# A change to a kernel

A Trainium2 kernel in raw Bass. Each change is traced through the code before it is run; then its result is given, and at the end why.

## The kernel

This version passes the check below.

~~~python
from contextlib import ExitStack
import numpy as np
import concourse.bass as bass
from concourse import mybir
ALU = mybir.AluOpType
ACT = mybir.ActivationFunctionType
F32 = mybir.dt.float32
F32R = mybir.dt.float32r
BF16 = mybir.dt.bfloat16
I32 = mybir.dt.int32
I16 = mybir.dt.int16
P = 128
B = 512
D = 128
F = 26
N = F + 1
NPAD = 32
RUN = 2
TILES = B // P
BANK = 512
H1, H2 = 512, 256
M1, M2 = H1 // P, H2 // P
ONEHOT_TABLES = [4, 10, 11, 0, 17, 19, 1, 20, 24, 5, 25, 3, 7, 8, 14]
VP = 125
CHUNKS = [8] * 3 + ([10] + [8] * 2) * 4
CH = max(CHUNKS)
SIZES = sorted(set(CHUNKS))
FIRST_COLUMN = {c: sum(x + 1 for x in SIZES if x < c) for c in SIZES}
ROW_COLUMNS = sum(c + 1 for c in SIZES)
UNITS = [[0], [1, 2], [3], [4, 5], [6], [7, 8], [9], [10, 11], [12], [13, 14]]
UNIT_OF = [u for u, members in enumerate(UNITS) for _ in members]
COMPARED = [CHUNKS[members[0]] - 1 for members in UNITS]
BEFORE_UNIT = [sum(COMPARED[:u]) for u in range(len(UNITS))]
UNIT_RING = 2
IDROW_RING = 3
SLOTS = max(CHUNKS[members[0]] * len(members) for members in UNITS)
assert sum(UNITS, []) == list(range(len(CHUNKS))) and all(len({CHUNKS[h] for h in m}) == 1 for m in UNITS)
LOW_BEFORE = []
_owed = []
for _u, _members in enumerate(UNITS):
    _end = COMPARED[_u]
    _places = {_c: [(h, half) for h in _owed] for half, _c in enumerate((3, 4))}
    for _c, half in ((4 if _u == 1 else _end, 0), (_end, 1)):
        _places[_c] = _places.get(_c, []) + [(_members[0], half)]
    LOW_BEFORE.append(_places)
    _owed = _members[1:]
LOW_AT_END = [(h, half) for h in _owed for half in range(2)]
VP_A = VP // 16 * 16
NOH = len(ONEHOT_TABLES)
TABLE_RING = 4
WORK_RING = 2
ROWS_RING = 2
COLUMNS = [[(0, B)]] * (NOH - 1) + [[(0, B // 2), (B // 2, B)]]
PIECES = NOH + 1
GATHERED = [f for f in range(F) if f not in ONEHOT_TABLES]
SOURCES = [f + 1 for f in GATHERED]
GROUP_SIZES = [4, 4, 3]
GROUP_STARTS = [sum(GROUP_SIZES[:i]) for i in range(len(GROUP_SIZES))]
GROUPS = [(t, SOURCES[i:i + k]) for t in range(TILES) for i, k in zip(GROUP_STARTS, GROUP_SIZES)]
assert sum(GROUP_SIZES) == len(SOURCES)
AFTER_LOOKUP = [[], [], [], [0], [1], [2], [3], [4], [5], [], [6], [7], [8], [9], []]
BETWEEN_PRODUCTS = [10, 11]
assert sum(AFTER_LOOKUP, []) + BETWEEN_PRODUCTS == list(range(len(GROUPS)))
GROUPS_UP_TO = [sum(t <= tile for t, _ in GROUPS) for tile in range(TILES)]
WARM_UP = 13
GATHERS_PER_LOOKUP = 3
GATHERS_AHEAD = 6
HIGH, LOW = PARTS = range(2)
def rounded(h, half):
    return h + 1 + (half if h == 0 else 1)
TRI = 3
TRIANGLE = []
_at = 0
for _i in range(0, N, TRI):
    TRIANGLE.append((_i, N - 1 - _i, _at))
    _at += TRI * (N - 1 - _i)
ZC = -(-_at // P)
ZUSED = _at
QUARTERS = 4
SPQ = NPAD // QUARTERS
def runs(features):
    out = []
    for slot, n in enumerate(features):
        if out and out[-1][1] + out[-1][2] == n:
            out[-1][2] += 1
        else:
            out.append([slot, n, 1])
    return out
def packed_w1(w1):
    first_row = [D + sum(N - 1 - a for a in range(i)) for i in range(N)]
    packed = np.zeros((ZC * P, H1), w1.dtype)
    for i, length, at in TRIANGLE:
        for u in range(TRI):
            left = N - 1 - (i + u)
            packed[at + u * length:at + u * length + left] = w1[first_row[i + u]:first_row[i + u] + left]
    chunks = list(packed.reshape(ZC, P, H1)) + [w1[0:D], w1[w1.shape[0] - D:]]
    return np.ascontiguousarray(np.stack(chunks, axis=1))
def build(nc, dense_by_column, ids, ids_by_table, tables, w1, w2, columns, identity, out):
    with ExitStack() as ctx:
        def sb(name, shape, dt):
            return ctx.enter_context(nc.sbuf_tensor(name, shape, dt))
        def sem(name):
            return ctx.enter_context(nc.semaphore(name))
        ident_sb = sb("ident_sb", [P, P], F32)
        row_id = sb("row_id", [P, ROW_COLUMNS], F32)
        distance = sb("distance", [VP, 2, B], F32)
        first_abs = sb("first_abs", [P, 1], F32)
        ident = ident_sb[:, :]
        zeros = sb("zeros", [P, BANK], BF16)
        ids_sb = sb("ids_sb", [P, TILES, F], I32)
        dense_sb = sb("dense_sb", [D, B], F32)
        rows_sb = sb("rows_sb", [P, ROWS_RING, len(GATHERED), D], F32)
        xt = sb("xt", [P, B // RUN, N, RUN], F32)
        table_sb = sb("table_sb", [P, TABLE_RING, CH * D], F32)
        parts_sb = [sb(f"part{i}_sb", [VP, WORK_RING, CH * D], F32R) for i in PARTS]
        idrow = sb("idrow", [P, IDROW_RING, 2, B], I16)
        onehot = sb("onehot", [VP, UNIT_RING, SLOTS, B], F32R)
        zz = table_sb[:, 0, 0:(N + 1) * NPAD].rearrange("p (m n) -> p m n", n=NPAD)
        z = table_sb[:, 1, 0:ZC * P]
        zt = table_sb[:, 1, ZC * P:3 * ZC * P].rearrange("p (t c b) -> p t c b", t=2, c=ZC)
        h1 = table_sb[:, 2, 0:2 * H1].rearrange("p (t m b) -> p t m b", t=2, m=M1)
        h2 = table_sb[:, 3, 0:TILES * H2].rearrange("p (t m b) -> p t m b", t=TILES, m=M2)
        w1_sb = sb("w1_sb", [P, ZC + 2, H1], F32)
        w1d = sb("w1d", [P, H1], F32)
        w2_sb = sb("w2_sb", [P, M1, H2], F32)
        columns_sb = sb("columns_sb", [P, M1 + 2 * M2], F32)
        b1_sb = columns_sb[:, 0:M1]
        b2_sb = columns_sb[:, M1:M1 + M2]
        w3_sb = columns_sb[:, M1 + M2:M1 + 2 * M2]
        y_sb = sb("y_sb", [P, P], F32)
        def bank(name, banks=1):
            return ctx.enter_context(nc.psum_tensor(name, [P, banks, BANK], F32))
        ps_a = bank("ps_a", 2)
        ps_rows = bank("ps_rows", 2)
        ps_gram = bank("ps_gram", 2)
        ps_z = bank("ps_z")
        ps_h2 = bank("ps_h2")
        SPB = NPAD // 2
        ids_landed = sem("ids_landed")
        ident_landed = sem("ident_landed")
        row_id_ready = sem("row_id_ready")
        dense_landed = sem("dense_landed")
        w1_landed = sem("w1_landed")
        layers_landed = sem("layers_landed")
        idrow_landed = [sem(f"idrow_landed{i}") for i in range(IDROW_RING)]
        table_landed = [sem(f"table_landed{i}") for i in range(TABLE_RING)]
        group_landed = [sem(f"group_landed{g}") for g in range(len(GROUPS))]
        zeros_ready = sem("zeros_ready")
        gram_zeroed = sem("gram_zeroed")
        w1d_summed = sem("w1d_summed")
        onehot_ready = sem("onehot_ready")
        last_onehot_ready = sem("last_onehot_ready")
        dense_copied = sem("dense_copied")
        distance_ready = sem("distance_ready")
        part_ready = [sem(f"part{i}_ready") for i in PARTS]
        lookup_done = sem("lookup_done")
        lookup_copied = sem("lookup_copied")
        group_turned = sem("group_turned")
        group_copied = sem("group_copied")
        gram_done = sem("gram_done")
        blocks_turned = sem("blocks_turned")
        triangle_packed = sem("triangle_packed")
        z_turned = sem("z_turned")
        z_copied = sem("z_copied")
        h1_done = sem("h1_done")
        h1_low_ready = sem("h1_low_ready")
        h1_high_ready = sem("h1_high_ready")
        h2_done = sem("h2_done")
        h2_ready = sem("h2_ready")
        y_done = sem("y_done")
        y_copied = sem("y_copied")
        stored = sem("stored")
        def unit_onehot(u, c):
            members = UNITS[u]
            chunks = CHUNKS[members[0]]
            slots = onehot[:, u % UNIT_RING, 0:len(members) * chunks, :]
            return slots.rearrange("p (i c) b -> p i c b", c=chunks)[:, :, c, :]
        def diagonal(i, length):
            flat, step = zz[:, :, :].rearrange("p m n -> p (m n)"), NPAD + 1
            first = i * step + 1
            return flat[:, first:first + TRI * step].rearrange("p (r l) -> p r l", r=TRI)[:, :, 0:length]
        def h1_block(t, m):
            banks = ps_rows if t % 2 else ps_a
            return banks[:, m // 2, (m % 2) * P:(m % 2 + 1) * P]
        def h2_block(t, m):
            return ps_a[:, m, 0:P] if t == TILES - 1 else ps_h2[:, 0, m * P:(m + 1) * P]
        def y_row(t):
            return ps_h2[NPAD * t:NPAD * t + 1, 0, H2:H2 + P]
        def load_ids(queue, u):
            first, n = UNITS[u][0], len(UNITS[u])
            queue.dma_start(idrow[:, u % IDROW_RING, 0:n, :], ids_by_table[:, first:first + n, :]) \
                 .then_inc(idrow_landed[u % IDROW_RING], 16)
        def load_first_table(queue, a, b):
            n = CHUNKS[0] * D
            rows = tables[ONEHOT_TABLES[0]].rearrange("(p c) d -> p (c d)", c=CHUNKS[0])
            queue.dma_start(table_sb[a:b, 0, 0:n], rows[a:b, :]).then_inc(table_landed[0], 16)
        block = ctx.enter_context(nc.Block())
        @block.sync
        def _(sp):
            def load_table(h):
                s, f = h % TABLE_RING, ONEHOT_TABLES[h]
                u = UNIT_OF[h]
                if h == UNITS[u][0]:
                    if u >= IDROW_RING:
                        sp.wait_ge(onehot_ready, BEFORE_UNIT[u - IDROW_RING] + COMPARED[u - IDROW_RING])
                        sp.wait_ge(distance_ready, u - IDROW_RING + 1)
                    load_ids(sp, u)
                if h >= TABLE_RING:
                    sp.wait_ge(part_ready[LOW], 2 * (h - TABLE_RING + 1))
                n = CHUNKS[h] * D
                rows = tables[f].rearrange("(p c) d -> p (c d)", c=CHUNKS[h])
                sp.dma_start(table_sb[0:VP_A, s, 0:n], rows[0:VP_A, :]).then_inc(table_landed[s], 16)
                sp.dma_start(table_sb[VP_A:VP, s, 0:n], rows[VP_A:VP, :]).then_inc(table_landed[s], 16)
            sp.dma_start(ids_sb[:, :, :], ids).then_inc(ids_landed, 16)
            load_first_table(sp, 0, VP_A)
            sp.wait_ge(idrow_landed[0], 16)
            for h in range(1, TABLE_RING):
                load_table(h)
            sp.dma_start(dense_sb[:, :], dense_by_column).then_inc(dense_landed, 16)
            sp.dma_start(ident_sb[:, :], identity).then_inc(ident_landed, 16)
            for h in range(TABLE_RING, NOH):
                load_table(h)
            sp.dma_start(w1_sb[:, :, :], w1).then_inc(w1_landed, 16)
            sp.dma_start(w2_sb[:, :, :], w2).then_inc(layers_landed, 16)
            sp.dma_start(columns_sb[:, :], columns).then_inc(layers_landed, 16)
            sp.wait_ge(y_copied, TILES)
            sp.dma_start(out.rearrange("(t p) o -> t (o p)", p=P), y_sb[0:P:NPAD, :]).then_inc(stored, 16)
            sp.wait_ge(stored, 16)
        @block.gpsimd
        def _(pool):
            for c in SIZES:
                first = FIRST_COLUMN[c]
                pool.iota(row_id[:, first:first + c], [[1, c]], base=0, channel_multiplier=c,
                          allow_small_or_imprecise_dtypes=True).then_inc(row_id_ready, 1)
                pool.iota(row_id[:, first + c:first + c + 1], [[1, 1]], base=1 - c, channel_multiplier=-c,
                          allow_small_or_imprecise_dtypes=True).then_inc(row_id_ready, 1)
            pool.wait_ge(ids_landed, 16)
            issued = 0
            for g, (t, features) in enumerate(GROUPS):
                if t >= ROWS_RING and t != GROUPS[g - 1][0]:
                    pool.wait_ge(group_turned, GROUPS_UP_TO[t - ROWS_RING])
                for n in features:
                    f = n - 1
                    if issued >= GATHERS_AHEAD and (issued - GATHERS_AHEAD) % GATHERS_PER_LOOKUP == 0:
                        pool.wait_ge(lookup_done, (issued - GATHERS_AHEAD) // GATHERS_PER_LOOKUP + 1)
                    issued += 1
                    pool.indirect_dma_start(
                        rows_sb[:, t % ROWS_RING, GATHERED.index(f), :], None, tables[f],
                        bass.IndirectOffsetOnAxis(ids_sb[:, t, f:f + 1], 0),
                    ).then_inc(group_landed[g], 16)
        @block.tensor
        def _(pe):
            def lookup(h, piece=0, quarters=range(4)):
                w, chunks, u = h % WORK_RING, CHUNKS[h], UNIT_OF[h]
                member = h - UNITS[u][0]
                a, b = COLUMNS[h][piece]
                if h + piece >= 2 and 0 in quarters:
                    pe.wait_ge(lookup_copied, h + piece - 1)
                for half in range(2):
                    for part in PARTS:
                        if 2 * half + part not in quarters:
                            continue
                        if part == HIGH:
                            pe.wait_ge(part_ready[HIGH], rounded(h, half))
                        else:
                            pe.wait_ge(part_ready[LOW], 2 * h + 1 + half)
                        for c in range(half * chunks // 2, (half + 1) * chunks // 2):
                            if part == HIGH and c < chunks - 1:
                                pe.wait_ge(onehot_ready, BEFORE_UNIT[u] + c + 1)
                            elif part == HIGH:
                                pe.wait_ge(last_onehot_ready, u + 1)
                            last = pe.matmul(ps_a[:, (h + piece) % 2, a:b], parts_sb[part][:, w, c * D:(c + 1) * D],
                                             unit_onehot(u, c)[:, member, a:b], start=(part == HIGH and c == 0),
                                             stop=(part == LOW and c == chunks - 1))
                if 3 in quarters:
                    last.then_inc(lookup_done, 1)
            def turn_group(g):
                t, features = GROUPS[g]
                if g >= 2:
                    pe.wait_ge(group_copied, g - 1)
                if g == 0:
                    pe.wait_ge(ident_landed, 16)
                pe.wait_ge(group_landed[g], 16 * len(features))
                for slot, n in enumerate(features):
                    last = pe.transpose(ps_rows[:, g % 2, slot * P:(slot + 1) * P],
                                        rows_sb[:, t % ROWS_RING, GATHERED.index(n - 1), :], ident)
                last.then_inc(group_turned, 1)
            def gram(t, quarter):
                half, first = divmod(quarter * SPQ, SPB)
                if quarter == 0:
                    pe.wait_ge(group_copied, GROUPS_UP_TO[t])
                    pe.wait_ge(lookup_copied, NOH + (t >= TILES // 2))
                    if t == 0:
                        pe.wait_ge(dense_copied, 1)
                        pe.wait_ge(gram_zeroed, 1)
                    else:
                        pe.wait_ge(blocks_turned, t)
                for s in range(first, first + SPQ):
                    for j in range(P // NPAD):
                        b = t * P + j * NPAD + half * SPB + s
                        x = xt[:, b // RUN, :, b % RUN]
                        last = pe.matmul(ps_gram[j * NPAD:j * NPAD + N, half, s * N:(s + 1) * N], x, x,
                                         start=True, stop=True)
                if quarter == QUARTERS - 1:
                    last.then_inc(gram_done, 1)
            def turn_z(t):
                pe.wait_ge(triangle_packed, t + 1)
                if t:
                    pe.wait_ge(z_copied, t)
                for c in range(ZC):
                    last = pe.transpose(ps_z[:, 0, c * P:(c + 1) * P], z[:, c * P:(c + 1) * P], ident)
                last.then_inc(z_turned, 1)
            def layer1_dense(t, k):
                if k == 0 and t == 0:
                    pe.wait_ge(w1d_summed, 1)
                    pe.wait_ge(lookup_copied, PIECES)
                elif k == 0 and t == 1:
                    pe.wait_ge(group_copied, len(GROUPS))
                elif t >= 2:
                    pe.wait_ge(h1_high_ready if k else h1_low_ready, t - 1)
                for m in range(2 * k, 2 * k + 2):
                    pe.matmul(h1_block(t, m), w1d[:, m * P:(m + 1) * P],
                              dense_sb[:, t * P:(t + 1) * P], start=(m % 2 == 0), stop=False, skip_group_check=True)
            def layer1_pairs(t, m):
                if m == 0:
                    if t == 0:
                        pe.wait_ge(w1_landed, 16)
                    pe.wait_ge(z_copied, t + 1)
                for c in range(ZC):
                    last = pe.matmul(h1_block(t, m), w1_sb[:, c, m * P:(m + 1) * P],
                                     zt[:, t % 2, c, :], start=False, stop=(c == ZC - 1), skip_group_check=True)
                if m % 2:
                    last.then_inc(h1_done, 1)
            def layer2(t, half):
                if half == 0:
                    pe.wait_ge(layers_landed, 32)
                    if t:
                        pe.wait_ge(h2_ready, M2 * t)
                pe.wait_ge(h1_high_ready if half else h1_low_ready, t + 1)
                for k in range(half * M1 // 2, (half + 1) * M1 // 2):
                    for m in range(M2):
                        last = pe.matmul(h2_block(t, m), w2_sb[:, k, m * P:(m + 1) * P], h1[:, t % 2, k, :],
                                         start=(k == 0 and m == 0), stop=(k == M1 - 1), skip_group_check=True)
                if half:
                    last.then_inc(h2_done, 1)
            def layer2_last():
                t = TILES - 1
                for half, ready in enumerate((h1_low_ready, h1_high_ready)):
                    pe.wait_ge(ready, t + 1)
                    for m in range(M2):
                        for k in range(half * M1 // 2, (half + 1) * M1 // 2):
                            last = pe.matmul(h2_block(t, m), w2_sb[:, k, m * P:(m + 1) * P], h1[:, t % 2, k, :],
                                             start=(k == 0), stop=(k == M1 - 1))
                        if half:
                            last.then_inc(h2_done, 1)
            def layer3(tiles):
                for k in range(M2):
                    if tiles[-1] == TILES - 1:
                        pe.wait_ge(h2_ready, M2 * (TILES - 1) + k + 1)
                    elif k == 0:
                        pe.wait_ge(h2_ready, M2 * (tiles[-1] + 1))
                    for t in tiles:
                        last = pe.matmul(y_row(t), w3_sb[:, k:k + 1], h2[:, t, k, :],
                                         start=(k == 0), stop=(k == M2 - 1))
                last.then_inc(y_done, 1)
            pe.wait_ge(zeros_ready, 1)
            for _ in range(WARM_UP):
                pe.matmul(ps_z[:, 0, :], zeros[:, 0:P], zeros[:, :], start=True, stop=True)
            for h in range(NOH):
                lookup(h)
                for g in AFTER_LOOKUP[h]:
                    turn_group(g)
            lookup(NOH - 1, 1, [0, 1])
            gram(0, 0)
            lookup(NOH - 1, 1, [2])
            gram(0, 1)
            lookup(NOH - 1, 1, [3])
            turn_group(BETWEEN_PRODUCTS[0])
            gram(0, 2)
            layer1_dense(0, 0)
            gram(0, 3)
            layer1_dense(0, 1)
            gram(1, 0)
            turn_group(BETWEEN_PRODUCTS[1])
            gram(1, 1)
            layer1_dense(1, 0)
            gram(1, 2)
            turn_z(0)
            gram(1, 3)
            layer1_dense(1, 1)
            for t in range(TILES - 2):
                for m in range(2):
                    layer1_pairs(t, m)
                gram(t + 2, 0)
                for m in range(2, M1):
                    layer1_pairs(t, m)
                gram(t + 2, 1)
                turn_z(t + 1)
                layer2(t, 0)
                gram(t + 2, 2)
                layer2(t, 1)
                for k in range(2):
                    layer1_dense(t + 2, k)
                gram(t + 2, 3)
            t = TILES - 2
            for m in range(M1):
                layer1_pairs(t, m)
            layer2(t, 0)
            turn_z(t + 1)
            layer2(t, 1)
            for m in range(M1):
                layer1_pairs(t + 1, m)
            layer3(range(TILES - 1))
            layer2_last()
            layer3([TILES - 1])
        @block.vector
        def _(dve):
            dve.memset(zeros[:, :], 0.0).then_inc(zeros_ready, 1)
            dve.memset(ps_gram[:, :, 0:SPB * N], 0.0).then_inc(gram_zeroed, 1)
            dve.wait_ge(row_id_ready, 2 * len(SIZES))
            def compare(u):
                members, w = UNITS[u], u % IDROW_RING
                n = len(members)
                dve.wait_ge(idrow_landed[w], 16 * (u // IDROW_RING + 1))
                if u >= UNIT_RING:
                    dve.wait_ge(lookup_done, UNITS[u - UNIT_RING][-1] + 1)
                first = FIRST_COLUMN[CHUNKS[members[0]]]
                for c in range(COMPARED[u]):
                    for h, half in LOW_BEFORE[u].get(c, []):
                        make_low(h, half)
                    dve.tensor_scalar(unit_onehot(u, c), idrow[0:VP, w, 0:n, :],
                                      row_id[0:VP, first + c:first + c + 1], None, ALU.is_equal).then_inc(onehot_ready, 1)
                for h, half in LOW_BEFORE[u].get(COMPARED[u], []):
                    make_low(h, half)
            def make_low(h, half):
                s, w, middle = h % TABLE_RING, h % WORK_RING, CHUNKS[h] // 2 * D
                columns = slice(middle, CHUNKS[h] * D) if half else slice(0, middle)
                dve.wait_ge(part_ready[HIGH], rounded(h, half))
                dve.tensor_tensor(parts_sb[LOW][:, w, columns], table_sb[0:VP, s, columns],
                                  parts_sb[HIGH][:, w, columns].bitcast(F32), ALU.subtract).then_inc(part_ready[LOW], 1)
            for u in range(len(UNITS)):
                compare(u)
            for h, half in LOW_AT_END:
                make_low(h, half)
            dve.wait_ge(part_ready[LOW], 2 * NOH)
            dve.memset(z[:, ZUSED:], 0.0)
            dve.wait_ge(w1_landed, 16)
            dve.tensor_tensor(w1d[:, :], w1_sb[:, ZC, :], w1_sb[:, ZC + 1, :], ALU.add).then_inc(w1d_summed, 1)
            def pack(t):
                dve.wait_ge(gram_done, t + 1)
                if t:
                    dve.wait_ge(triangle_packed, t)
                blocks = ps_gram[:, :, 0:SPB * N].rearrange("p k (s m) -> p m k s", m=N)
                dve.transpose(zz[:, 0:N, :], blocks).then_inc(blocks_turned, 1)
                dve.wait_ge(blocks_turned, t + 1)
                if t:
                    dve.wait_ge(z_turned, t)
                for i, length, at in TRIANGLE:
                    last = dve.tensor_copy(
                        z[:, at:at + TRI * length].rearrange("p (r l) -> p r l", r=TRI),
                        diagonal(i, length))
                last.then_inc(triangle_packed, 1)
            def relu1_high(t):
                dve.wait_ge(h1_done, 2 * (t + 1))
                if t == 0:
                    dve.wait_ge(layers_landed, 32)
                if t >= 2:
                    dve.wait_ge(h2_done, t - 1)
                for m in range(M1 // 2, M1):
                    last = dve.tensor_scalar(h1[:, t % 2, m, :], h1_block(t, m),
                                             b1_sb[:, m:m + 1], 0.0, ALU.add, ALU.max)
                last.then_inc(h1_high_ready, 1)
            for t in range(2):
                pack(t)
            for t in range(TILES):
                relu1_high(t)
                if t + 2 < TILES:
                    pack(t + 2)
        @block.scalar
        def _(act):
            def round_table(h):
                s, w = h % TABLE_RING, h % WORK_RING
                act.wait_ge(table_landed[s], 32 * (h // TABLE_RING + 1))
                if h >= WORK_RING:
                    act.wait_ge(lookup_done, h - WORK_RING + 1)
                n = CHUNKS[h] * D
                for first, end in ((0, n // 2), (n // 2, n)) if h == 0 else ((0, n),):
                    act.copy(parts_sb[HIGH][:, w, first:end], table_sb[0:VP, s, first:end]).then_inc(part_ready[HIGH], 1)
            def last_onehot(u):
                members, w = UNITS[u], u % IDROW_RING
                n, chunks = len(members), CHUNKS[members[0]]
                negated = FIRST_COLUMN[chunks] + chunks
                act.wait_ge(idrow_landed[w], 16 * (u // IDROW_RING + 1))
                if u:
                    act.wait_ge(last_onehot_ready, u)
                act.activation(distance[:, 0:n, :], idrow[0:VP, w, 0:n, :], ACT.Abs, bias=row_id[0:VP, negated:negated + 1]) \
                   .then_inc(distance_ready, 1)
                if u >= UNIT_RING:
                    act.wait_ge(lookup_done, UNITS[u - UNIT_RING][-1] + 1)
                act.wait_ge(distance_ready, u + 1)
                act.activation(unit_onehot(u, chunks - 1), distance[:, 0:n, :], ACT.Relu, bias=1.0, scale=-1.0) \
                   .then_inc(last_onehot_ready, 1)
            def copy_lookup(h, piece=0):
                act.wait_ge(lookup_done, h + piece + 1)
                a, b = COLUMNS[h][piece]
                act.copy(xt[:, a // RUN:b // RUN, ONEHOT_TABLES[h] + 1, :],
                         ps_a[:, (h + piece) % 2, a:b].rearrange("p (q r) -> p q r", r=RUN)).then_inc(lookup_copied, 1)
            def copy_group(g):
                t, features = GROUPS[g]
                act.wait_ge(group_turned, g + 1)
                for slot, n, count in runs(features):
                    last = act.copy(
                        xt[:, t * P // RUN:(t + 1) * P // RUN, n:n + count, :].rearrange("p q n r -> p n q r"),
                        ps_rows[:, g % 2, slot * P:(slot + count) * P].rearrange("p (n q r) -> p n q r", n=count, r=RUN))
                last.then_inc(group_copied, 1)
            def copy_z(t):
                act.wait_ge(z_turned, t + 1)
                if t >= 2:
                    act.wait_ge(h1_done, 2 * (t - 1))
                act.copy(zt[:, t % 2, :, :], ps_z[:, 0, 0:ZC * P].rearrange("p (c b) -> p c b", c=ZC)).then_inc(z_copied, 1)
            def relu1_low(t):
                act.wait_ge(h1_done, 2 * t + 1)
                if t == 0:
                    act.wait_ge(layers_landed, 32)
                if t >= 2:
                    act.wait_ge(h2_done, t - 1)
                for m in range(M1 // 2):
                    last = act.activation(h1[:, t % 2, m, :], h1_block(t, m), ACT.Relu, bias=b1_sb[:, m:m + 1])
                last.then_inc(h1_low_ready, 1)
            def relu2(t):
                for m in range(M2):
                    act.wait_ge(h2_done, t + 1 + (m if t == TILES - 1 else 0))
                    act.activation(h2[:, t, m, :], h2_block(t, m), ACT.Relu, bias=b2_sb[:, m:m + 1]) \
                       .then_inc(h2_ready, 1)
            def copy_y(t):
                act.wait_ge(y_done, 2 if t == TILES - 1 else 1)
                act.copy(y_sb[NPAD * t:NPAD * t + 1, :], y_row(t)).then_inc(y_copied, 1)
            load_ids(act, 0)
            load_first_table(act, VP_A, VP)
            act.wait_ge(zeros_ready, 1)
            act.activation(first_abs[:, :], zeros[:, 0:1], ACT.Abs)
            act.wait_ge(row_id_ready, 2 * len(SIZES))
            last_onehot(0)
            for h in range(WORK_RING):
                round_table(h)
            last_onehot(1)
            for h in range(NOH):
                copy_lookup(h)
                if h + WORK_RING < NOH:
                    round_table(h + WORK_RING)
                u = UNIT_OF[h]
                if h == UNITS[u][-1] and u + UNIT_RING < len(UNITS):
                    last_onehot(u + UNIT_RING)
                if h == WORK_RING:
                    act.wait_ge(dense_landed, 16)
                    act.copy(xt[:, :, 0, :], dense_sb[:, :].rearrange("p (q r) -> p q r", r=RUN)).then_inc(dense_copied, 1)
                for g in AFTER_LOOKUP[h]:
                    copy_group(g)
            copy_lookup(NOH - 1, 1)
            for g in BETWEEN_PRODUCTS:
                copy_group(g)
            copy_z(0)
            for t in range(TILES - 1):
                relu1_low(t)
                copy_z(t + 1)
                relu2(t)
            t = TILES - 1
            relu1_low(t)
            for done in range(TILES - 1):
                copy_y(done)
            relu2(t)
            copy_y(t)
_INPUTS = [f"tbl_{f}" for f in range(F)]
def kernel(**inputs):
    import concourse.bacc as bacc
    from concourse.bass_utils import run_bass_kernel_spmd
    nc = bacc.Bacc("TRN2", target_bir_lowering=False, num_devices=1)
    arrays = {name: np.ascontiguousarray(inputs[name]) for name in _INPUTS}
    arrays["dense_by_column"] = np.ascontiguousarray(np.asarray(inputs["r_dense_features"]).T)
    ids = np.asarray(inputs["ids"])
    by_table = ids.T[ONEHOT_TABLES].astype(np.int16)
    arrays["ids_by_table"] = np.ascontiguousarray(np.broadcast_to(by_table[None, :, :], (P, NOH, B)))
    arrays["ids"] = np.ascontiguousarray(ids.reshape(TILES, P, F).transpose(1, 0, 2))
    arrays["w1"] = packed_w1(np.asarray(inputs["W_top1"]))
    arrays["w2"] = np.ascontiguousarray(np.asarray(inputs["W_top2"]).reshape(M1, P, H2).transpose(1, 0, 2))
    b1, b2, w3 = (np.asarray(inputs[name]) for name in ("b_top1", "b_top2", "W_top3"))
    arrays["columns"] = np.ascontiguousarray(
        np.concatenate([b1.reshape(M1, P).T, b2.reshape(M2, P).T, w3.reshape(M2, P).T], axis=1))
    arrays["identity"] = np.eye(P, dtype=np.float32)
    a = {name: nc.dram_tensor(name, x.shape, mybir.dt.from_np(x.dtype), kind="ExternalInput").ap()
         for name, x in arrays.items()}
    out = nc.dram_tensor("y", (B, 1), F32, kind="ExternalOutput").ap()
    build(nc, a["dense_by_column"], a["ids"], a["ids_by_table"], [a[f"tbl_{f}"] for f in range(F)],
          a["w1"], a["w2"], a["columns"], a["identity"], out)
    result = run_bass_kernel_spmd(nc, [arrays], core_ids=[0])
    return result.results[0]["y"]
~~~

## The check

Each version is built for the chip and then run in the instruction-level simulator with its race detector on. The run must end, and the outputs must be finite and agree with the reference within bounds. A version can fail by a data race, a semaphore race, a deadlock, NaN or inf, wrong values, a read of memory that it has not written, or a refusal by the build. The simulator fills memory that was never written with NaN and refuses most reads of bytes that still belong to an earlier tile.

## Change 1, to the kernel above

~~~diff
--- before.py
+++ after.py
@@ -20,14 +20,14 @@
 BANK = 512
 H1, H2 = 512, 256
 M1, M2 = H1 // P, H2 // P
-ONEHOT_TABLES = [4, 10, 11, 0, 17, 19, 1, 20, 24, 5, 25, 3, 7, 8, 14]
+ONEHOT_TABLES = [4, 10, 11, 17, 19, 5, 20, 24, 25, 3, 8, 14]
 VP = 125
-CHUNKS = [8] * 3 + ([10] + [8] * 2) * 4
+CHUNKS = [8] * 5 + [10] + [8] * 6
 CH = max(CHUNKS)
 SIZES = sorted(set(CHUNKS))
 FIRST_COLUMN = {c: sum(x + 1 for x in SIZES if x < c) for c in SIZES}
 ROW_COLUMNS = sum(c + 1 for c in SIZES)
-UNITS = [[0], [1, 2], [3], [4, 5], [6], [7, 8], [9], [10, 11], [12], [13, 14]]
+UNITS = [[0], [1, 2], [3, 4], [5], [6, 7], [8, 9], [10, 11]]
 UNIT_OF = [u for u, members in enumerate(UNITS) for _ in members]
 COMPARED = [CHUNKS[members[0]] - 1 for members in UNITS]
 BEFORE_UNIT = [sum(COMPARED[:u]) for u in range(len(UNITS))]
@@ -53,18 +53,17 @@
 COLUMNS = [[(0, B)]] * (NOH - 1) + [[(0, B // 2), (B // 2, B)]]
 PIECES = NOH + 1
 GATHERED = [f for f in range(F) if f not in ONEHOT_TABLES]
-SOURCES = [f + 1 for f in GATHERED]
-GROUP_SIZES = [4, 4, 3]
+ORDER = [0] + [f + 1 for f in ONEHOT_TABLES] + [f + 1 for f in GATHERED]
+FIRST_GATHERED = 1 + NOH
+GROUP_SIZES = [4, 4, 4, 2]
 GROUP_STARTS = [sum(GROUP_SIZES[:i]) for i in range(len(GROUP_SIZES))]
-GROUPS = [(t, SOURCES[i:i + k]) for t in range(TILES) for i, k in zip(GROUP_STARTS, GROUP_SIZES)]
-assert sum(GROUP_SIZES) == len(SOURCES)
-AFTER_LOOKUP = [[], [], [], [0], [1], [2], [3], [4], [5], [], [6], [7], [8], [9], []]
-BETWEEN_PRODUCTS = [10, 11]
-assert sum(AFTER_LOOKUP, []) + BETWEEN_PRODUCTS == list(range(len(GROUPS)))
-GROUPS_UP_TO = [sum(t <= tile for t, _ in GROUPS) for tile in range(TILES)]
+GROUPS = [(t, i, k) for t in range(TILES) for i, k in zip(GROUP_STARTS, GROUP_SIZES)]
+assert sum(GROUP_SIZES) == len(GATHERED)
+AFTER_LOOKUP = [[], [], [0], [1], [], [2], [3], [4], [], [5], [6], [7]]
+LOOKED_UP_BESIDE = sum(len(gs) for gs in AFTER_LOOKUP)
+assert sum(AFTER_LOOKUP, []) == list(range(LOOKED_UP_BESIDE)) and len(AFTER_LOOKUP) == NOH
+GROUPS_UP_TO = [sum(t <= tile for t, _, _ in GROUPS) for tile in range(TILES)]
 WARM_UP = 13
-GATHERS_PER_LOOKUP = 3
-GATHERS_AHEAD = 6
 HIGH, LOW = PARTS = range(2)
 def rounded(h, half):
     return h + 1 + (half if h == 0 else 1)
@@ -78,21 +77,14 @@
 ZUSED = _at
 QUARTERS = 4
 SPQ = NPAD // QUARTERS
-def runs(features):
-    out = []
-    for slot, n in enumerate(features):
-        if out and out[-1][1] + out[-1][2] == n:
-            out[-1][2] += 1
-        else:
-            out.append([slot, n, 1])
-    return out
 def packed_w1(w1):
     first_row = [D + sum(N - 1 - a for a in range(i)) for i in range(N)]
     packed = np.zeros((ZC * P, H1), w1.dtype)
     for i, length, at in TRIANGLE:
         for u in range(TRI):
-            left = N - 1 - (i + u)
-            packed[at + u * length:at + u * length + left] = w1[first_row[i + u]:first_row[i + u] + left]
+            for k, other in enumerate(ORDER[i + u + 1:]):
+                low, high = sorted((ORDER[i + u], other))
+                packed[at + u * length + k] = w1[first_row[low] + high - low - 1]
     chunks = list(packed.reshape(ZC, P, H1)) + [w1[0:D], w1[w1.shape[0] - D:]]
     return np.ascontiguousarray(np.stack(chunks, axis=1))
 def build(nc, dense_by_column, ids, ids_by_table, tables, w1, w2, columns, identity, out):
@@ -180,10 +172,11 @@
             first = i * step + 1
             return flat[:, first:first + TRI * step].rearrange("p (r l) -> p r l", r=TRI)[:, :, 0:length]
         def h1_block(t, m):
-            banks = ps_rows if t % 2 else ps_a
-            return banks[:, m // 2, (m % 2) * P:(m % 2 + 1) * P]
+            return ps_a[:, t % 2, m * P:(m + 1) * P]
         def h2_block(t, m):
-            return ps_a[:, m, 0:P] if t == TILES - 1 else ps_h2[:, 0, m * P:(m + 1) * P]
+            if t == TILES - 1:
+                return (ps_rows if m else ps_a)[:, 0, 0:P]
+            return ps_h2[:, 0, m * P:(m + 1) * P]
         def y_row(t):
             return ps_h2[NPAD * t:NPAD * t + 1, 0, H2:H2 + P]
         def load_ids(queue, u):
@@ -235,17 +228,13 @@
                 pool.iota(row_id[:, first + c:first + c + 1], [[1, 1]], base=1 - c, channel_multiplier=-c,
                           allow_small_or_imprecise_dtypes=True).then_inc(row_id_ready, 1)
             pool.wait_ge(ids_landed, 16)
-            issued = 0
-            for g, (t, features) in enumerate(GROUPS):
-                if t >= ROWS_RING and t != GROUPS[g - 1][0]:
+            for g, (t, first, n) in enumerate(GROUPS):
+                if t >= ROWS_RING and first == 0:
                     pool.wait_ge(group_turned, GROUPS_UP_TO[t - ROWS_RING])
-                for n in features:
-                    f = n - 1
-                    if issued >= GATHERS_AHEAD and (issued - GATHERS_AHEAD) % GATHERS_PER_LOOKUP == 0:
-                        pool.wait_ge(lookup_done, (issued - GATHERS_AHEAD) // GATHERS_PER_LOOKUP + 1)
-                    issued += 1
+                for k in range(first, first + n):
+                    f = GATHERED[k]
                     pool.indirect_dma_start(
-                        rows_sb[:, t % ROWS_RING, GATHERED.index(f), :], None, tables[f],
+                        rows_sb[:, t % ROWS_RING, k, :], None, tables[f],
                         bass.IndirectOffsetOnAxis(ids_sb[:, t, f:f + 1], 0),
                     ).then_inc(group_landed[g], 16)
         @block.tensor
@@ -275,15 +264,15 @@
                 if 3 in quarters:
                     last.then_inc(lookup_done, 1)
             def turn_group(g):
-                t, features = GROUPS[g]
+                t, first, n = GROUPS[g]
                 if g >= 2:
                     pe.wait_ge(group_copied, g - 1)
                 if g == 0:
                     pe.wait_ge(ident_landed, 16)
-                pe.wait_ge(group_landed[g], 16 * len(features))
-                for slot, n in enumerate(features):
+                pe.wait_ge(group_landed[g], 16 * n)
+                for slot in range(n):
                     last = pe.transpose(ps_rows[:, g % 2, slot * P:(slot + 1) * P],
-                                        rows_sb[:, t % ROWS_RING, GATHERED.index(n - 1), :], ident)
+                                        rows_sb[:, t % ROWS_RING, first + slot, :], ident)
                 last.then_inc(group_turned, 1)
             def gram(t, quarter):
                 half, first = divmod(quarter * SPQ, SPB)
@@ -314,13 +303,11 @@
                 if k == 0 and t == 0:
                     pe.wait_ge(w1d_summed, 1)
                     pe.wait_ge(lookup_copied, PIECES)
-                elif k == 0 and t == 1:
-                    pe.wait_ge(group_copied, len(GROUPS))
                 elif t >= 2:
                     pe.wait_ge(h1_high_ready if k else h1_low_ready, t - 1)
                 for m in range(2 * k, 2 * k + 2):
                     pe.matmul(h1_block(t, m), w1d[:, m * P:(m + 1) * P],
-                              dense_sb[:, t * P:(t + 1) * P], start=(m % 2 == 0), stop=False, skip_group_check=True)
+                              dense_sb[:, t * P:(t + 1) * P], start=(m == 0), stop=False, skip_group_check=True)
             def layer1_pairs(t, m):
                 if m == 0:
                     if t == 0:
@@ -375,41 +362,58 @@
             lookup(NOH - 1, 1, [2])
             gram(0, 1)
             lookup(NOH - 1, 1, [3])
-            turn_group(BETWEEN_PRODUCTS[0])
+            turn_group(8)
             gram(0, 2)
             layer1_dense(0, 0)
             gram(0, 3)
             layer1_dense(0, 1)
+            turn_group(9)
             gram(1, 0)
-            turn_group(BETWEEN_PRODUCTS[1])
+            turn_group(10)
             gram(1, 1)
             layer1_dense(1, 0)
             gram(1, 2)
             turn_z(0)
             gram(1, 3)
             layer1_dense(1, 1)
-            for t in range(TILES - 2):
-                for m in range(2):
-                    layer1_pairs(t, m)
-                gram(t + 2, 0)
-                for m in range(2, M1):
-                    layer1_pairs(t, m)
-                gram(t + 2, 1)
-                turn_z(t + 1)
-                layer2(t, 0)
-                gram(t + 2, 2)
-                layer2(t, 1)
-                for k in range(2):
-                    layer1_dense(t + 2, k)
-                gram(t + 2, 3)
-            t = TILES - 2
+            turn_group(11)
+            layer1_pairs(0, 0)
+            layer1_pairs(0, 1)
+            gram(2, 0)
+            layer1_pairs(0, 2)
+            layer1_pairs(0, 3)
+            gram(2, 1)
+            turn_z(1)
+            layer2(0, 0)
+            gram(2, 2)
+            turn_group(12)
+            layer2(0, 1)
+            layer1_dense(2, 0)
+            layer1_dense(2, 1)
+            gram(2, 3)
+            layer1_pairs(1, 0)
+            layer1_pairs(1, 1)
+            turn_group(13)
+            layer1_pairs(1, 2)
+            layer1_pairs(1, 3)
+            turn_z(2)
+            layer2(1, 0)
+            turn_group(14)
+            layer2(1, 1)
+            layer1_dense(3, 0)
+            layer1_dense(3, 1)
+            layer1_pairs(2, 0)
+            layer1_pairs(2, 1)
+            turn_group(15)
+            for quarter in range(QUARTERS):
+                gram(3, quarter)
+            layer1_pairs(2, 2)
+            layer1_pairs(2, 3)
+            layer2(2, 0)
+            layer2(2, 1)
+            turn_z(3)
             for m in range(M1):
-                layer1_pairs(t, m)
-            layer2(t, 0)
-            turn_z(t + 1)
-            layer2(t, 1)
-            for m in range(M1):
-                layer1_pairs(t + 1, m)
+                layer1_pairs(3, m)
             layer3(range(TILES - 1))
             layer2_last()
             layer3([TILES - 1])
@@ -470,12 +474,14 @@
                     last = dve.tensor_scalar(h1[:, t % 2, m, :], h1_block(t, m),
                                              b1_sb[:, m:m + 1], 0.0, ALU.add, ALU.max)
                 last.then_inc(h1_high_ready, 1)
-            for t in range(2):
-                pack(t)
-            for t in range(TILES):
-                relu1_high(t)
-                if t + 2 < TILES:
-                    pack(t + 2)
+            pack(0)
+            pack(1)
+            relu1_high(0)
+            pack(2)
+            relu1_high(1)
+            pack(3)
+            relu1_high(2)
+            relu1_high(3)
         @block.scalar
         def _(act):
             def round_table(h):
@@ -503,16 +509,14 @@
             def copy_lookup(h, piece=0):
                 act.wait_ge(lookup_done, h + piece + 1)
                 a, b = COLUMNS[h][piece]
-                act.copy(xt[:, a // RUN:b // RUN, ONEHOT_TABLES[h] + 1, :],
+                act.copy(xt[:, a // RUN:b // RUN, 1 + h, :],
                          ps_a[:, (h + piece) % 2, a:b].rearrange("p (q r) -> p q r", r=RUN)).then_inc(lookup_copied, 1)
             def copy_group(g):
-                t, features = GROUPS[g]
+                t, first, n = GROUPS[g]
+                slots = slice(FIRST_GATHERED + first, FIRST_GATHERED + first + n)
                 act.wait_ge(group_turned, g + 1)
-                for slot, n, count in runs(features):
-                    last = act.copy(
-                        xt[:, t * P // RUN:(t + 1) * P // RUN, n:n + count, :].rearrange("p q n r -> p n q r"),
-                        ps_rows[:, g % 2, slot * P:(slot + count) * P].rearrange("p (n q r) -> p n q r", n=count, r=RUN))
-                last.then_inc(group_copied, 1)
+                act.copy(xt[:, t * P // RUN:(t + 1) * P // RUN, slots, :].rearrange("p q n r -> p n q r"),
+                         ps_rows[:, g % 2, 0:n * P].rearrange("p (n q r) -> p n q r", n=n, r=RUN)).then_inc(group_copied, 1)
             def copy_z(t):
                 act.wait_ge(z_turned, t + 1)
                 if t >= 2:
@@ -557,19 +561,28 @@
                 for g in AFTER_LOOKUP[h]:
                     copy_group(g)
             copy_lookup(NOH - 1, 1)
-            for g in BETWEEN_PRODUCTS:
+            for g in (8, 9, 10):
                 copy_group(g)
             copy_z(0)
-            for t in range(TILES - 1):
-                relu1_low(t)
-                copy_z(t + 1)
-                relu2(t)
-            t = TILES - 1
-            relu1_low(t)
+            copy_group(11)
+            relu1_low(0)
+            copy_z(1)
+            copy_group(12)
+            relu2(0)
+            relu1_low(1)
+            copy_group(13)
+            copy_z(2)
+            copy_group(14)
+            relu2(1)
+            relu1_low(2)
+            copy_group(15)
+            relu2(2)
+            copy_z(3)
+            relu1_low(3)
             for done in range(TILES - 1):
                 copy_y(done)
-            relu2(t)
-            copy_y(t)
+            relu2(TILES - 1)
+            copy_y(TILES - 1)
 _INPUTS = [f"tbl_{f}" for f in range(F)]
 def kernel(**inputs):
     import concourse.bacc as bacc
~~~

### Trace

1. Hunks in order.
- Constants: NOH 15→12, seven units, 14 gathered tables in groups 4,4,4,2 (16 groups), new `ORDER`, `AFTER_LOOKUP` covers groups 0..7; `rows_sb` grows.
- `runs` removed; `packed_w1` permutes rows by `ORDER`.
- `h1_block`: all four m blocks of tile t in the single bank `ps_a[:, t % 2]`. `h2_block` of tile 3: m=0 in `ps_a` bank 0, m=1 in `ps_rows` bank 0.
- Pool: `lookup_done` throttle removed, indices by k.
- `turn_group`: indices only.
- `layer1_dense`: `group_copied` wait for t=1 removed; `start=(m == 0)`.
- PE, DVE, ACT schedules unrolled; `copy_lookup` writes slot 1+h; `copy_group` one copy.

2. Table shapes. In the old code h=0..14 pair with chunks 8,8,8,10,8,8,10,8,8,10,...: tables 0, 1, 5, 7 have 10 chunks (h=3,6,9,12); 4,10,11,17,19,20,24,25,3,8,14 have 8. New list: 4,10,11,17,19 at 8, table 5 at h=5 with 10, then 20,24,25,3,8,14 at 8. All match; unit [5] is alone with 10. Units equal in chunks, so the assert holds. SLOTS stays 16 and CH 10; PIECES is now 13.

3. SBUF space, bytes per partition: ident 512, row_id 80, distance 4096, first_abs 4, zeros 1024, ids 416, dense 2048, rows_sb 2·14·128·4 = 14336 (was 11264), xt 55296, table_sb 20480, parts 20480, idrow 6144, onehot 65536. ZUSED = 3·(26+23+…+2) = 378, ZC=3: w1_sb 10240, w1d 2048, w2 4096, columns 32, y_sb 512. Sum: 512+80+4096+4+1024+416+2048 = 8180; +14336 = 22516; +55296 = 77812; +40960 = 118772; +6144 = 124916; +65536 = 190452; +10240+2048+4096+32+512 = 207380. The Trainium skill (SBUF — State Buffer) gives about 208 KiB usable; margin about 5,400 bytes, enough for alignment. It fits.

4. `LOW_BEFORE` order. u0: low(0,0),(0,1) at end. u1: owed empty, (1,0) at c=4, (1,1) at 7, owed [2]. u2 [3,4]: (2,0) at 3, (2,1) at 4, (3,·) at 7. u3 [5]: (4,·) at 3,4, (5,·) at 9. u4: owed empty, (6,·) at 7. u5: (7,·),(8,·). u6: (9,·),(10,·); end (11,·). Increments come in h order, so `2 * h + 1 + half` names the right one. Is there a cycle? compare(2) waits `lookup_done` ≥1. Low(2,0) needs round_table(2), after copy_lookup(0). Low(3) needs round_table(3): lookup_done ≥2, lookup(1) needs only unit 1 and low(1). compare(3) waits lookup_done ≥3 (lookup 2, lows made in compare(2)). Low(4) needs round_table(4), lookup_done ≥3. last_onehot(2) sits after h=0, last_onehot(3) after h=2, before lookup(5) needs it. compare(4) waits lookup_done ≥5: lookup(4) needs lows of compare(3), done. No cycle in the lookup phase.

5. Pool. GROUPS_UP_TO = [4,8,12,16]. Tile 2 (g=8) overwrites `rows_sb` slot 0 after `group_turned` ≥4, tile 3 after ≥8. The removed throttle guarded no bytes; each group has its own semaphore. `turn_group(g)` waits `group_copied` ≥ g−1 for bank g%2. Ordered.

6. Feature order. xt slot 0 dense, 1..12 one-hot, 13..26 gathered (`FIRST_GATHERED` 13, first+n up to 14): all 27 slots written. `packed_w1` maps the pair (ORDER[i+u], other) to its row with low<high; the Gram is symmetric. Values agree.

7. Accumulation in the new h1 bank. `start=(m == 0)` clears the bank's bits; m=1..3 dense matmuls find clear bits and overwrite; pairs add. Tile 1 uses bank 1, so no other first matmul falls inside tile 0's group. lookup(11,1) uses bank (11+1)%2 = 0 and is issued fully before `layer1_dense(0,0)`, which waits `lookup_copied` ≥13; that also covers bank 1 for t=1. The removed `group_copied` wait is not needed there, since h1 no longer uses `ps_rows`.

8. Who touches `ps_a` bank 0 while tile 0 is live? `layer1_pairs` has `if m % 2: last.then_inc(h1_done, 1)`, so `h1_done` reaches 1 after pairs(0,1). `relu1_low(0)`: `act.wait_ge(h1_done, 2 * t + 1)` = 1, then ACT reads `h1_block(0,0)` and `(0,1)`, columns 0..255 of bank 0. PE goes on: gram(2,0), then `layer1_pairs(0, 2)` and `(0, 3)`, writing columns 256..511 of the same bank 0, all 128 partitions. Does PE wait for the ACT read? pairs waits only at m==0. gram(2,0) waits `group_copied` ≥12, `lookup_copied` ≥13, `blocks_turned` ≥2. `group_copied` 12 comes from copy_group(11), which ACT issues before `relu1_low(0)`; it says nothing of the relu. `h1_low_ready` is first waited on in layer2(0,0), after pairs(0,3). So a TensorE write and a ScalarE read share bank 0 with no order. In the old layout m=0,1 lay in bank 0 and m=2,3 in bank 1, which kept them apart. The Trainium skill (PSUM — Partial Sum Buffer) states that two engines on the same bank and quadrant collide even at disjoint columns, and that guarding goes by bank, not by address.

9. The same bank, ACT against DVE. `relu1_high(0)` waits `h1_done` ≥2 and reads columns 256..511 of bank 0; no wait on `h1_low_ready`. It is unordered with ACT's read of that bank: reads against reads collide too. This repeats for tiles 1..3.

10. Reuse for t≥2. `layer1_dense(2,0)` waits `h1_low_ready` ≥1 and writes bank 0 with start; DVE's high read of tile 0 is covered by layer2(0,1), issued earlier, which waits `h1_high_ready` ≥1. Closed. For t=3 layer2(1,1) does the same.

11. Deadlock before step 8? gram(0,0) needs `group_copied` ≥4 (g=3 after lookup 6). turn_group(8) needs `group_copied` ≥7 and gathers released by `group_turned` ≥4. ACT copy_lookup(11,1) needs lookup_done 13, issued before turn_group(8). gram(1,0) needs `group_copied` ≥8 and `blocks_turned` ≥1 from pack(0). turn_group(10) needs copy 8, turn_group(11) copy 9. copy_z(0) follows copy_group(10); turn_z(0) needs pack(0). The path reaches pairs(0,·) freely.

12. Later waits. turn_group(13) needs copy 11; ACT relu1_low(1) needs h1_done 3 from pairs(1,1), issued before it. gram(3,0) needs `group_copied` 16: ACT runs relu1_low(2) (h1_done 5, h2_done 1) then copy_group(15); both available. DVE pack(3) precedes relu1_high(2); gram(3,·) precedes layer2(2,1). relu2(2) before copy_z(3): layer2(2,1) precedes turn_z(3). No cycle. layer2_last writes `ps_a` bank 0 after `h1_high_ready` 3 (layer2(2,1)) and `ps_rows` bank 0 after `group_copied` 16; h1 of tile 3 is in bank 1.

13. Weighing. Build, space, values and waits hold. The unordered pair in step 8, ACT reading `ps_a` bank 0 while pairs(0,2) writes it, has no semaphore edge on any schedule and comes first; step 9 follows. The bytes are disjoint, so the outcome depends on the detector checking by bank; the Trainium skill does not say how the simulator does so. The forecast is a PSUM bank conflict reported as a data race.

Verdict before the run: it fails with a data race (chance of passing: 10 in 100).

### Result

The version failed with a data race.

~~~text
PsumBankConflict: PSUM bank conflict (core 0): PE WRITE(ps_a) and the earlier Activation READ(ps_a) both use PSUM bank 0, partitions 0-31, and nothing orders them: the earlier instruction is Activation instruction #59 and engine PE is only synchronized with Activation instructions through #57.
Prior Instruction I-1770 : ACT Activation out=[dt.float32@table_sb_set+2688:[[5120, 128], [1, 128]]] in=[dt.float32@ps_a_set+128:[[1024, 128], [1, 128]], dt.float32@columns_sb_set+1:[[8, 128], [1, 1]], 1, 0] func=ActivationFunctionType.Relu  update:S[h1_low_ready]++1
Current Instruction I-1066 :  PE Matmult out=[dt.float32@ps_a_set+256:[[1024, 128], [1, 128]]] in=[dt.float32@table_sb_set+1664:[[5120, 128], [1, 128]], dt.float32@w1_sb_set+256:[[2560, 128], [1, 128]]] start_tensor_calc=False stop_tensor_calc=False tile_size=(128, 128) tile_position=(0, 0) 
~~~

## Trying a fix

Step 8 found this fault: the PE write is `ps_a_set+256`, block m=2; Activation's earlier read is `ps_a_set+128`, m=1, both in bank 0. Step 9 names the sibling, ACT against DVE. Whole-bank ordering is needed; `copy_group(15)` must then move ahead, because `gram(3, 0)` awaits it.

~~~diff
--- before.py
+++ after.py
@@ -467,4 +467,5 @@
             def relu1_high(t):
                 dve.wait_ge(h1_done, 2 * (t + 1))
+                dve.wait_ge(h1_low_ready, t + 1)
                 if t == 0:
                     dve.wait_ge(layers_landed, 32)
@@ -524,5 +525,5 @@
                 act.copy(zt[:, t % 2, :, :], ps_z[:, 0, 0:ZC * P].rearrange("p (c b) -> p c b", c=ZC)).then_inc(z_copied, 1)
             def relu1_low(t):
-                act.wait_ge(h1_done, 2 * t + 1)
+                act.wait_ge(h1_done, 2 * (t + 1))
                 if t == 0:
                     act.wait_ge(layers_landed, 32)
@@ -575,6 +576,6 @@
             copy_group(14)
             relu2(1)
+            copy_group(15)
             relu1_low(2)
-            copy_group(15)
             relu2(2)
             copy_z(3)
~~~

ACT now reads only after all four blocks of a tile are written, and DVE reads after ACT. PE reuses the bank only after both ready counts. The risk is deadlock: without the swap, `relu1_low(2)` would await pairs behind `gram(3, 0)`, which awaits `copy_group(15)`. With it, that copy needs only `turn_group(15)`. Other tiles have no such loop. A later, hidden fault remains possible, but the remaining bank uses are ordered. Chance of passing: 88 in 100.

The patched version passed the check.

The pass confirms the waits and the reordering together; no hunk was tested alone, and the patched version was not run on a chip. It cures the fault within one bank per tile. For tiles 0, 1 and 3 it gives up the overlap of `relu1_low` with the upper pairs and with `relu1_high`; tile 2 had no such overlap, because its upper pairs already came after `relu1_low(2)` through `copy_group(15)` and `gram(3, 0)`. "`copy_group(15)` must then move ahead" is too strong: moving `layer1_pairs(2, 2)` and `(2, 3)` before `gram(3, 0)` would also break that loop.

## Why change 1 failed

The deciding rule is in the message and in the page on PSUM that step 8 names: two engines may not use one bank and quadrant unordered, even at disjoint columns. In the original kernel `m // 2` put m=0,1 and m=2,3 in different banks, so the early release of `relu1_low` was safe.

A chip would be harmed where the two accesses overlap in time: that page reports a collision error and wrong data for the reader (not run).

The trace in hindsight. The forecast was right, and step 8 decided it. The result settles the doubt of step 13, since the simulator reported the conflict although the columns are disjoint, and it bears out steps 3 and 11: the kernel was built and ran to that point. Step 2 inferred table shapes from the old `CHUNKS`, as the inputs are not printed.

Step 9 goes too far with "This repeats for tiles 1..3". For tile 2, `copy_group(15)` follows `relu1_low(2)`, `gram(3, 0)` waits for that copy, and the upper pairs that release `relu1_high(2)` come after it, so those two reads were ordered. Tiles 0, 1 and 3 had no such edge. The run stopped before it reported this second conflict; the patched version closes it with `dve.wait_ge(h1_low_ready, t + 1)`.

To carry over. When a change moves PSUM blocks that are signalled ready at different times into one bank, list for that bank every reader released by an early increment. Check that each later matmul into the same quadrants of the bank, and each read or write of them by another engine, is ordered against it by semaphores, directly or through a chain of waits and queue order, even at disjoint columns.
